# A change to a kernel

A Trainium2 kernel in raw Bass. Each change is traced through the code before it is run; then its result is given, and at the end why.

## The inputs

From the reference program:

~~~python
kernel_name = 'mk_rec_standalone_d1_rec_r8_1f0f46'
_drawn_inputs = setup_inputs
def setup_inputs(seed: int=0):
    np.random.seed(seed)
    _w = jnp.asarray
    def _rec_inputs():
        import jax
        import jax.numpy as jnp
        _rk = jax.random.key(seed)
        r_hist_items = -0.000161372 + 0.999968 * jax.random.normal(jax.random.fold_in(_rk, 1), (512, 200, 128), jnp.float32)
        r_hist_mask = jax.random.bernoulli(jax.random.fold_in(_rk, 2), 0.5013, (512, 200))
        r_hist_age_hours = jax.random.uniform(jax.random.fold_in(_rk, 3), (512, 200), jnp.float32, 0.0, 168)
        r_hist_popularity = jax.random.uniform(jax.random.fold_in(_rk, 4), (512, 200), jnp.float32, 0.0, 0.999999)
        return (r_hist_items, r_hist_mask, r_hist_age_hours, r_hist_popularity)
    r_hist_items, r_hist_mask, r_hist_age_hours, r_hist_popularity = _rec_inputs()
    def _L0_rec_setup():
        import jax, jax.numpy as jnp
        import numpy as np
        B, T, D = (512, 200, 128)
        K_SHORT = 5
        key = jax.random.key(seed)
        ks = jax.random.split(key, 8)
        hist_items = jax.random.normal(ks[0], (B, T, D), dtype=jnp.float32)
        hist_mask = jax.random.randint(ks[1], (B, T), 0, 2).astype(bool)
        hist_mask = hist_mask.at[:, 0].set(True)
        hist_age_hours = jax.random.uniform(ks[2], (B, T), dtype=jnp.float32) * 168.0
        hist_popularity = jax.random.uniform(ks[3], (B, T), dtype=jnp.float32)
        s = 1.0 / float(np.sqrt(D))
        Wq = jax.random.normal(ks[4], (D, D), dtype=jnp.float32) * s
        Wk = jax.random.normal(ks[5], (D, D), dtype=jnp.float32) * s
        Wv = jax.random.normal(ks[6], (D, D), dtype=jnp.float32) * s
        gate_w = jax.random.normal(ks[7], (1, 2), dtype=jnp.float32) * 0.5
        gate_b = jnp.zeros((1,), dtype=jnp.float32)
        ln_gamma = jnp.ones((D,), dtype=jnp.float32)
        ln_beta = jnp.zeros((D,), dtype=jnp.float32)
        decay_alpha = jnp.asarray(0.05, dtype=jnp.float32)
        return {'hist_items': hist_items, 'hist_mask': hist_mask, 'hist_age_hours': hist_age_hours, 'hist_popularity': hist_popularity, 'Wq': Wq, 'Wk': Wk, 'Wv': Wv, 'gate_w': gate_w, 'gate_b': gate_b, 'ln_gamma': ln_gamma, 'ln_beta': ln_beta, 'decay_alpha': decay_alpha}
    _L0_rec_all = _L0_rec_setup()
    _L0_rec_in = {k: v for k, v in _L0_rec_all.items() if k in ('Wq', 'Wk', 'Wv', 'gate_w', 'gate_b', 'ln_gamma', 'ln_beta', 'decay_alpha')}
    del _L0_rec_all
    return {'r_hist_items': r_hist_items, 'r_hist_mask': r_hist_mask, 'r_hist_age_hours': r_hist_age_hours, 'r_hist_popularity': r_hist_popularity, 'L0_rec_Wq': _L0_rec_in['Wq'], 'L0_rec_Wk': _L0_rec_in['Wk'], 'L0_rec_Wv': _L0_rec_in['Wv'], 'L0_rec_gate_w': _L0_rec_in['gate_w'], 'L0_rec_gate_b': _L0_rec_in['gate_b'], 'L0_rec_ln_gamma': _L0_rec_in['ln_gamma'], 'L0_rec_ln_beta': _L0_rec_in['ln_beta'], 'L0_rec_decay_alpha': _L0_rec_in['decay_alpha']}
def setup_inputs(seed=0):
    import zlib
    import numpy as np
    out = dict(_drawn_inputs(seed))
    spreads = {'L0_rec_ln_gamma': (1.0, 0.2), 'L0_rec_ln_beta': (0.0, 0.1)}
    factors = {'r_hist_popularity': 64.0, 'L0_rec_gate_w': 8.0}
    for name, (base, spread) in spreads.items():
        noise = np.random.default_rng([zlib.crc32(name.encode()), seed]).standard_normal(out[name].shape)
        drawn = base * np.exp(spread * noise) if base else spread * noise
        out[name] = jnp.asarray(drawn.astype(out[name].dtype))
    for name, factor in factors.items():
        out[name] = (out[name] * factor).astype(out[name].dtype)
    return out
~~~

## The kernel

This version passes the check below. Parts that the changes do not touch are left out, as marked.

~~~python
import concourse.bass as bass
from concourse import mybir
from concourse.alu_op_type import AluOpType as ALU
from contextlib import ExitStack
F32 = mybir.dt.float32
U8 = mybir.dt.uint8
I32 = mybir.dt.int32
U32 = mybir.dt.uint32
ACT = mybir.ActivationFunctionType
AX = mybir.AxisListType
NUSER, NITEM, D = 512, 200, 128
P = 128
LAST = 5
PU = 8
ROWS = NITEM // PU
TU = P // PU
NTILE = NUSER // TU
PAIR = 2
NPAIR = NTILE // PAIR
GP = 4
NGROUP = NPAIR // GP
SLOTS = 10
PROWS = PAIR * ROWS
CG = 4
LONE_ROW_AFTER = ROWS // 2 - CG
PUSERS = PAIR * TU
SLOTS_OF_GROUP = GP * PAIR
MEAN_AT = 2 * D
WX_BEHIND = 6
LEAD = 7
LAST_TILE = NTILE - 1
ROWS_AHEAD = 4
LAST_PAIR = NPAIR - 1
FIRST_LONE = NTILE - 2 * PAIR
KEPT_AT, FIRST_KEPT = 8, 4
HALF = 12
LATE_PAIRS = 2
BIG, FLOOR, TINY = 3.0e38, -1.0e38, 1e-12
Q32 = 32
SCALE = float(D) ** -0.5
DOTS, DOTS_LAST, MORE_DOTS = 17, 21, range(2, 7)
GPROD = ROWS - DOTS
POOL_IOTA = 6
POOL_CONSTANTS = 20
POOL_SPREAD = 23
HALVES = GP // PAIR
FIRST_FOLD = WX_BEHIND + 2 * PAIR
BLOCKS = P // Q32
GATE_STEP = 4
ST_AT = 2 * Q32
DVE_BANKS = 3
GROUP_ROWS = GP * PROWS
POOL_OWN = 3
BUSY_FIRST, BUSY_LEAD, BUSY_LAST = 13, (6, 8, 7, 2, 3, 3), {NTILE - 4: 6}
def build(nc, items, mask, age, pop, Wq, Wk, Wv, gate_w, gate_b, gamma, beta, decay_alpha, out):
    items_t = items.rearrange("u t d -> (u t d)").rearrange("(g p n) -> g p n", p=P, n=ROWS * D)
    items_rows = items.rearrange("u t d -> (u t) d")
# ... lines 58 to 61 left out
    with ctx:
        def sb(name, shape, dt=F32):
            return ctx.enter_context(nc.sbuf_tensor(name, shape, dt))
        def bank(name):
            return ctx.enter_context(nc.psum_tensor(name, [P, 512], F32))
        def sem(name):
            return ctx.enter_context(nc.semaphore(name))
# ... lines 69 to 91 left out
        st = sb("st", [P, 5, NGROUP])
        soft, tiny = sb("soft", [P, 8]), sb("tiny", [P, 1])
        stay_ = sb("stay", [P, NGROUP])
        junk_v = sb("junk_v", [P, PAIR, DOTS_LAST, D])
        first_row = sb("first_row", [P, NGROUP], U32)
        user0 = sb("user0", [P, NGROUP])
        taken = sb("taken", [P, LAST, D])
        lw = sb("lw", [P, NGROUP, LAST])
        short = sb("short", [P, D])
# ... lines 101 to 105 left out
        mean_p = sb("mean_p", [P, PAIR, TU, PU])
        query = sb("query", [P, 2, PAIR, D])
        gprod = sb("gprod", [P, PAIR, GPROD * D])
        score = sb("score", [P, 2, PAIR, ROWS])
        kept = sb("kept", [P, 2, PAIR, ROWS + 1])
        pmax, pmax_t = sb("pmax", [P, Q32]), sb("pmax_t", [P, Q32])
        numax = sb("numax", [P, Q32 // PU])
        nmax_p = sb("nmax_p", [P, 2, Q32])
        ex = sb("ex", [P, PAIR, ROWS])
        wsum = sb("wsum", [P, GP * PAIR])
        wsum_blk = sb("wsum_blk", [P, GP * PAIR, TU])
        wx = sb("wx", [P, 2, PAIR, 2 * D])
# ... lines 118 to 128 left out
        hide_v, at = ps_dve[:, 0:GROUP_ROWS], GROUP_ROWS
# ... lines 130 to 148 left out
        short_part = sem("short_part")
# ... lines 150 to 154 left out
        mean_done, mean_copied = sem("mean_done"), sem("mean_copied")
        query_done, query_ready = sem("query_done"), sem("query_ready")
        gprod_ready = sem("gprod_ready")
        dots_done, gsums_done = sem("dots_done"), sem("gsums_done")
        kept_ready, pmax_ready, pmax_turned = sem("kept_ready"), sem("pmax_ready"), sem("pmax_turned")
        numax_ready, nmax_ready = sem("numax_ready"), sem("nmax_ready")
        exp_done, pblk_ready, last_block_ready = sem("exp_done"), sem("pblk_ready"), sem("last_block_ready")
        wx_done, wx_copied, wx_folded = sem("wx_done"), sem("wx_copied"), sem("wx_folded")
        half_copied, att_turned = sem("half_copied"), sem("att_turned")
        wsum_ready, den_done, rden_ready, scale_ready = (
            sem("wsum_ready"), sem("den_done"), sem("rden_ready"), sem("scale_ready"))
        att_t_ready, long_done = sem("att_t_ready"), sem("long_done")
        user_ready, bn_ready, mv_ready, var_ready = sem("user_ready"), sem("bn_ready"), sem("mv_ready"), sem("var_ready")
# ... lines 168 to 171 left out
        def steps(step, last_step, first=0):
            for s in range(first, last_step + 1):
                step(s // GP, s % GP)
        def slots(slot, first=0):
            for n in range(first, NTILE + WX_BEHIND + 3):
                slot(n)
        def tile(n):
            return 0 <= n < NTILE
        def query_slot(n):
            return n if n < LEAD else n + 1
        def dots_of(n):
            return DOTS_LAST if n == LAST_TILE or n in MORE_DOTS else DOTS
        def masked_blocks(n):
            return n + 1 if n < PAIR else n // PAIR + PAIR
        def weighted_blocks(n):
            return n // PAIR + 1 if n < FIRST_LONE else FIRST_LONE // PAIR + 1 + n - FIRST_LONE
        def at(s, t):
            return (s * PAIR + t) % SLOTS
# ... lines 190 to 194 left out
        def has(s, back, n=NPAIR):
            return 0 <= s - back < n
        def sum_bank(s, t):
            return ps_acc[2 * (s * PAIR + t) % 3]
# ... lines 199 to 241 left out
        def _(pool):
# ... lines 243 to 258 left out
            def build_pblk(n, tiles=PAIR):
                s, t = divmod(n, PAIR)
                pool.wait_ge(exp_done, n + tiles)
                if n >= 2 * PAIR:
                    pool.wait_ge(wx_done, n - 2 * PAIR + tiles)
                nc.gpsimd.tensor_tensor(pblk[:, s % 2, t:t + tiles, :, :].rearrange("p t r u -> p (t r) u"),
                                        own[:, :].unsqueeze(1).broadcast_to([P, tiles * ROWS, TU]),
                                        ex[:, t:t + tiles, :].rearrange("p t r -> p (t r)").unsqueeze(2).broadcast_to(
                                            [P, tiles * ROWS, TU]), ALU.mult).then_inc(pblk_ready, 1)
            def products(n):
                s, t = divmod(n, PAIR)
# ... lines 270 to 276 left out
            def inverse_deviation(q):
                pool.wait_ge(var_ready, q + 1)
                nc.gpsimd.tensor_tensor(rstd[:, :], vare[:, :], half[:, :], ALU.pow).then_inc(rstd_ready, 1)
# ... lines 280 to 308 left out
            def gather(g):
                if has(g, 1):
                    pool.wait_ge(short_part, g * LAST)
                nc.gpsimd.indirect_dma_start(
                    out=taken[:, :, :].rearrange("p i d -> p (i d)"), out_offset=None, in_=items_rows,
                    in_offset=bass.IndirectOffsetOnAxis(ap=first_row[:, g:g + 1], axis=0)).then_inc(gathered, 16)
            def slot(n):
                g, i = divmod(n, SLOTS_OF_GROUP)
                w = n - WX_BEHIND + 1
                if w == LAST_TILE - 1:
                    build_pblk(w, 1)
                elif tile(w) and w % PAIR == 0 and w < FIRST_LONE:
                    build_pblk(w)
                if i == 0 and has(g, 2, NGROUP):
                    inverse_deviation(g - 2)
                if tile(n + 2) and n % PAIR == 0:
                    build_mblk(n + 2)
                if n == 2:
                    add_decay()
# ... lines 328 to 338 left out
                    gather_context(2 * n + 1)
                if n == LEAD - 1:
                    gather(0)
                if i == 6 and 0 < g < NGROUP:
                    gather(g)
            def gather_context(j):
                q, (dst, src) = j // 2, ((pop_taken, pop_rows), (age_taken, age_rows))[j % 2]
                nc.gpsimd.indirect_dma_start(
                    out=dst[:, q, :], out_offset=None, in_=src,
                    in_offset=bass.IndirectOffsetOnAxis(ap=first_row[:, q:q + 1], axis=0)).then_inc(last_gathered, 16)
# ... lines 349 to 351 left out
        def _(pe):
# ... lines 353 to 370 left out
            def keep_busy(dst, count):
                turned = own_rows[:, :, :].rearrange("p c u -> p (c u)")
                for _ in range(count):
                    nc.tensor.matmul(dst, turned, turned, start=True, stop=True)
# ... lines 375 to 377 left out
            def make_query(s, t):
                pe.wait_ge(mean_copied, s * PAIR + t + 1)
                if not has(s, 1):
                    pe.wait_ge(wqk_ready, 1)
                if has(s, 1):
                    pe.wait_ge(dots_done, (s - 1) * PAIR + t + 1)
                nc.tensor.matmul(c_query[t], mean_p[:, t, :, :].rearrange("p u c -> p (u c)"), wqk[:, :],
                                 start=True, stop=True).then_inc(query_done, 1)
# ... lines 386 to 402 left out
            def turn_half(half):
                c = half % HALVES * PAIR * PUSERS
                pe.wait_ge(half_copied, half + 1)
                if half == 0:
                    pe.wait_ge(pool_setup, POOL_SPREAD)
                nc.tensor.matmul(ps_group[:, c:c + PAIR * PUSERS], att_half[:, half % HALVES, :],
                                 gather_users[:, :, :, :].rearrange("p b t u -> p (b t u)"), start=True, stop=True
                                 ).then_inc(att_turned, 1)
# ... lines 411 to 429 left out
            def sum_weights(g):
                pe.wait_ge(wsum_ready, g)
                if g == 1:
                    pe.wait_ge(gate_ready, 1)
                nc.tensor.matmul(ps_fin[:, 0:1], wsum_blk[:, :, :].rearrange("p t u -> p (t u)"), ones[:, :],
                                 start=True, stop=True).then_inc(den_done, 1)
            def make_long(g):
                pe.wait_ge(att_t_ready, g)
                pe.wait_ge(rden_ready, g)
                nc.tensor.matmul(ps_fin[:, 256:384], att_t[:, :], wv_t[:, :], start=True, stop=True).then_inc(long_done, 1)
            def slot(n):
                g, i = divmod(n, SLOTS_OF_GROUP)
                w = n - WX_BEHIND
                if tile(n):
                    masked_sums(n)
                if n < NTILE and n >= FIRST_FOLD and (n - FIRST_FOLD) % (2 * PAIR) == 0:
                    fold_half((n - FIRST_FOLD) // (2 * PAIR))
                if i == SLOTS_OF_GROUP - 1 and 0 < g < NGROUP:
                    pe.wait_ge(half_copied, g * HALVES)
                    turn_half((g - 1) * HALVES)
                    turn_half((g - 1) * HALVES + 1)
                if n == 0:
                    pe.wait_ge(ld_weights, 32)
                    nc.tensor.matmul(ps_group[:, 0:D], wq[:, :], wk[:, :], start=True, stop=True).then_inc(wqk_done, 1)
                early = n < 2 * WX_BEHIND
                if early and tile(n - 1) and query_slot(n - 1) == n:
                    make_query(*divmod(n - 1, PAIR))
                if tile(w):
# ... lines 458 to 463 left out
                    make_mean(*divmod(n, PAIR))
                if tile(n) and query_slot(n) == n:
                    make_query(*divmod(n, PAIR))
                if n == NTILE + 3:
                    fold_half(HALVES * NGROUP - 2)
                if n == NTILE + 5:
                    turn_half(HALVES * NGROUP - 2)
                    fold_half(HALVES * NGROUP - 1)
                if n == NTILE + 6:
                    turn_half(HALVES * NGROUP - 1)
                if i == 4 and 0 < g < NGROUP:
                    sum_weights(g)
                if i == 7 and 0 < g:
                    make_long(g)
                if n < len(BUSY_LEAD):
                    keep_busy(ps_group[:, D:2 * D], BUSY_LEAD[n])
                if n == 5:
                    pe.wait_ge(ld_wv, 16)
                    nc.tensor.transpose(ps_group[:, 0:D], wv[:, :], ident[:, :]).then_inc(wv_turned, 1)
            pe.wait_ge(pool_setup, POOL_OWN + 1)
            keep_busy(ps_group[:, D:2 * D], BUSY_FIRST)
            pe.wait_ge(pool_setup, POOL_CONSTANTS)
# ... lines 486 to 491 left out
        def _(act):
            def sum_products(n, a, b):
                s, t = divmod(n, PAIR)
                if a == 0:
                    if has(s, 2):
                        act.wait_ge(kept_ready, s - 1)
                    act.wait_ge(gprod_ready, s * PAIR + t + 1)
                for r in range(a, b):
                    src = gprod[:, t, r * D:(r + 1) * D]
                    at_row = dots_of(n) + r
                    ins = nc.scalar.activation(src, src, ACT.Copy, accum_out=score[:, s % 2, t, at_row:at_row + 1])
                if b == ROWS - dots_of(n):
                    ins.then_inc(gsums_done, 1)
            def copy_sums(n):
                s, t = divmod(n, PAIR)
                act.wait_ge(sum_done, s * PAIR + t + 1)
                if has(s, 1):
                    act.wait_ge(mean_done, (s - 1) * PAIR + t + 1)
                nc.scalar.activation(sums[:, t, :], sum_bank(s, t)[:, 0:D], ACT.Copy,
                                     scale=rcnt_rows[:, bass.ds(s * PAIR + t, 1)]).then_inc(sum_copied, 1)
            def copy_weighted(n):
                s, t = divmod(n, PAIR)
                if has(s, 2):
                    act.wait_ge(wx_folded, s // PAIR)
                act.wait_ge(wx_done, s * PAIR + t + 1)
                nc.scalar.activation(wx[:, s % 2, t, :], wx_bank(s, t)[:, 0:2 * D], ACT.Copy).then_inc(wx_copied, 1)
# ... lines 518 to 522 left out
            def copy_query(n):
                s, t = divmod(n, PAIR)
                act.wait_ge(query_done, s * PAIR + t + 1)
                if has(s, 2):
                    act.wait_ge(gprod_ready, (s - 2) * PAIR + t + 1)
                nc.scalar.activation(query[:, s % 2, t, :], c_query[t], ACT.Copy).then_inc(query_ready, 1)
            def exponential(n):
                s, t = divmod(n, PAIR)
                act.wait_ge(nmax_ready, s + 1 + (t if s == LAST_PAIR else 0))
                if has(s, 1):
                    act.wait_ge(pblk_ready, weighted_blocks((s - 1) * PAIR + t))
                if s % GP == 0 and has(s, 1) and t == 0:
                    act.wait_ge(wsum_ready, s // GP)
                i = (s % GP) * PAIR + t
                nc.scalar.activation(ex[:, t, :], kept[:, s % 2, t, 0:ROWS], ACT.Exp, bias=nmax_p[:, s % 2, t:t + 1],
                                     accum_out=wsum[:, i:i + 1]).then_inc(exp_done, 1)
            def log_decay():
                act.wait_ge(alpha_ready, 1)
                act.wait_ge(ld_age_s, 16 * BLOCKS)
                nc.scalar.activation(decay_s[:, :], decay_s[:, :], ACT.Exp, scale=soft[:, 5:6]).then_inc(decay_exp, 1)
                act.wait_ge(decay_exp, 1)
                act.wait_ge(tiny_ready, 1)
                nc.scalar.activation(decay_s[:, :], decay_s[:, :], ACT.Ln, bias=tiny[:, :]).then_inc(decay_ln, 1)
# ... lines 546 to 548 left out
            def copy_att(g):
                act.wait_ge(att_turned, g * HALVES)
                nc.scalar.activation(att_t[:, :], ps_group[:, 0:P], ACT.Copy).then_inc(att_t_ready, 1)
            def copy_half(half):
                at_d = 2 * D + D * (half % HALVES)
                if half >= HALVES:
                    act.wait_ge(att_turned, half - HALVES + 1)
                act.wait_ge(wx_folded, half + 1)
                nc.scalar.activation(att_half[:, half % HALVES, :], ps_group[:, at_d:at_d + D], ACT.Copy).then_inc(half_copied, 1)
            def lead_slot(n):
                copy_sums(n)
                copy_mean(n)
                copy_query(n)
                if n == 2:
                    log_decay()
                if n == 2 * PAIR:
                    exponential(0)
                    exponential(1)
                if tile(n - 1):
                    sum_products(n - 1, 0, ROWS - dots_of(n - 1))
            def slot(n):
                w = n - WX_BEHIND - 1
                if n < LEAD:
                    lead_slot(n)
                    return
                if n == NTILE + 1:
                    sum_products(n - 3, ROWS_AHEAD, GPROD)
                    exponential(n - 5)
                    exponential(n - 4)
                if n == NTILE + 2:
                    sum_products(LAST_TILE, 0, ROWS - DOTS_LAST)
                if n == NTILE + 3:
                    exponential(LAST_TILE - 1)
                if n == NTILE + 5:
                    copy_half(HALVES * NGROUP - 2)
                    exponential(LAST_TILE)
                if tile(w) and n != NTILE + 2:
                    copy_weighted(w)
                if n > LEAD and n % (2 * PAIR) == 2 * PAIR - 1 and n <= NTILE:
                    copy_half(n // (2 * PAIR) - 2)
                if n == NTILE + 7:
                    copy_half(HALVES * NGROUP - 1)
                    copy_att(NGROUP)
                if tile(n - 1) and query_slot(n - 1) == n:
                    copy_mean(n - 1)
                if n > LEAD + 1 and n <= NTILE and tile(n - 3) and dots_of(n - 3) == DOTS:
                    sum_products(n - 3, ROWS_AHEAD, GPROD)
                if n % PAIR == 1 and n <= NTILE:
                    exponential(n - 5)
                    exponential(n - 4)
                if tile(n):
                    copy_sums(n)
                if SLOTS_OF_GROUP < n < NTILE and n % SLOTS_OF_GROUP == SLOTS_OF_GROUP - 1:
                    copy_att(n // SLOTS_OF_GROUP)
                if n == NTILE + 1:
                    copy_weighted(w + 1)
                elif n > LEAD and tile(n - 2):
                    sum_products(n - 2, 0, ROWS_AHEAD)
                if tile(n - 1) and query_slot(n - 1) == n:
                    copy_query(n - 1)
                if n == PAIR * GATE_STEP + 2:
                    exp_gate()
# ... lines 611 to 621 left out
        def _(dve):
# ... lines 623 to 627 left out
            V = nc.vector
# ... lines 629 to 712 left out
                ins.then_inc(short_part, 1)
            def group_hide(g):
                link(V.tensor_copy(hide_v, hide[:, g * GROUP_ROWS:(g + 1) * GROUP_ROWS]))
            def part(s, t):
                return (slice(0, PAIR), s + 1) if t is None else (slice(t, t + 1), s + 1 + t)
            def mask_scores(s, k, t=None):
                tiles, n = part(s, t)
                dve.wait_ge(gsums_done, s * PAIR + tiles.stop)
                dve.wait_ge(dots_done, s * PAIR + tiles.stop)
                if has(s, 2) and tiles.start == 0:
                    dve.wait_ge(exp_done, (s - 1) * PAIR)
                V.tensor_tensor(kept[:, s % 2, tiles, 0:ROWS], score[:, k % 2, tiles, :],
                                hide_v[:, (k % GP) * PROWS:(k % GP + 1) * PROWS].rearrange("p (t r) -> p t r", t=PAIR)[:, tiles, :],
                                ALU.add).then_inc(kept_ready, 1)
            def partition_max(s, t=None):
                tiles, n = part(s, t)
                dve.wait_ge(kept_ready, n)
                V.tensor_reduce(pmax[:, tiles], kept[:, s % 2, tiles, :], AX.X, ALU.max
                                ).then_inc(pmax_ready, 1)
            def turn_max(s, t=None):
                tiles, n = part(s, t)
                dve.wait_ge(pmax_ready, n)
                V.transpose(pmax_t[:, :], pmax[:, :]).then_inc(pmax_turned, 1)
            def user_max(s, t=None):
                tiles, n = part(s, t)
                dve.wait_ge(pmax_turned, n)
                V.tensor_reduce(numax[:, :], pmax_t[:, :].rearrange("p (u c) -> p u c", c=PU), AX.X, ALU.max, negate=True
                                ).then_inc(numax_ready, 1)
            def turn_user_max(s, t=None):
                tiles, n = part(s, t)
                dve.wait_ge(numax_ready, n)
                if t == 1:
                    dve.wait_ge(exp_done, s * PAIR + 1)
                V.transpose(nmax_p[:, s % 2, :].rearrange("p (u c) -> p u c", c=PU),
                            numax[:, :].unsqueeze(2).broadcast_to([P, Q32 // PU, PU])).then_inc(nmax_ready, 1)
            def user_maxima(s, k, i, t):
                if i == 0:
                    mask_scores(s, k, t)
                if i == 2:
                    partition_max(s, t)
                if i == 4:
                    turn_max(s, t)
                if i == 6:
                    user_max(s, t)
                if i == 8:
                    turn_user_max(s, t)
            def last_block():
                dve.wait_ge(exp_done, NTILE)
                dve.wait_ge(wx_done, NTILE - 2 * PAIR)
                V.tensor_tensor(pblk[:, LAST_PAIR % 2, PAIR - 1, :, :], own_v.unsqueeze(1).broadcast_to([P, ROWS, TU]),
                                ex[:, PAIR - 1, :].unsqueeze(2).broadcast_to([P, ROWS, TU]), ALU.mult
                                ).then_inc(last_block_ready, 1)
            def lay_out_sums(s):
                dve.wait_ge(exp_done, (s - 1) * PAIR)
                V.tensor_tensor(wsum_blk[:, :, :], own_v.unsqueeze(1).broadcast_to([P, GP * PAIR, TU]),
                                wsum[:, :].unsqueeze(2).broadcast_to([P, GP * PAIR, TU]), ALU.mult
                                ).then_inc(wsum_ready, 1)
            def dots(s, k, t, a, b):
                if a == 0:
                    dve.wait_ge(query_ready, s * PAIR + t + 1)
                for r in range(a, b):
                    ins = V.scalar_tensor_tensor(out=junk_v[:, t, r, :], in0=x[:, at(s, t), r * D:(r + 1) * D],
                                                 scalar=1.0, in1=c_query[t], op0=ALU.mult, op1=ALU.mult,
                                                 accum_out=score[:, k % 2, t, r:r + 1])
                if a < b == dots_of(s * PAIR + t):
                    ins.then_inc(dots_done, 1)
            def finish_scales(g):
                dve.wait_ge(den_done, g)
                V.reciprocal(rden_v, ps_fin[:, 0:1]).then_inc(rden_ready, 1)
# ... lines 782 to 804 left out
            def finish_scale(g):
                dve.wait_ge(rstd_ready, g)
                dve.wait_ge(centred_ready, g)
                V.scalar_tensor_tensor(out=y[:, bass.ds(g - 1, 1), :].rearrange("p q d -> p (q d)"), in0=user_v,
                                       scalar=rstd[:, :], in1=bet[:, :], op0=ALU.mult, op1=ALU.add
                                       ).then_inc(y_ready, 1)
            def step(g, k):
                s = g * GP + k
                fin = has(g, 1, NGROUP)
                if s == GATE_STEP:
                    setup_gate()
                for i in range(dots_of(s * PAIR - 1)):
                    if i == (1 if g < NGROUP else DOTS - 3) and k == 0 and has(g, 2, NGROUP):
                        finish_scale(g - 1)
                    if i == DOTS - 2 and k == 1 and fin and has(s, 0):
                        lay_out_sums(s)
                    if 2 < i < 3 + LAST and k == 2 and fin and has(s, 0):
                        short_term(g - 1, i - 3)
                    if s - 1 == LAST_PAIR:
                        user_maxima(s - 1, k - 1, i - FIRST_KEPT, 0)
                    if 0 <= s - 2 < LATE_PAIRS:
                        user_maxima(s - 2, k - 2, i - FIRST_KEPT, None)
                    if has(s, 1):
                        dots(s - 1, k - 1, 1, i, i + 1)
                if s == 3:
# ... lines 830 to 832 left out
                if s > 1 and k == 1 and has(s, 1):
                    group_hide(g)
                parts = {}
                if k == 3 and fin:
                    parts = {2: finish_user, 3: finish_stats, 4: finish_moments, 5: finish_variance, 14: finish_centre}
                    if g == NGROUP:
                        parts[15] = finish_scale
                if k == 2 and fin:
                    parts = {3: finish_scales}
                for i in range(dots_of(s * PAIR)):
                    if has(s, 1) and s - 1 >= LATE_PAIRS:
                        user_maxima(s - 1, k - 1, i - KEPT_AT, 1 if s - 1 == LAST_PAIR else None)
                        if i == KEPT_AT + 8:
                            if not has(s, 0) and fin and k == 0:
                                last_block()
                                for j in range(LAST):
                                    if j == LAST - 2:
                                        lay_out_sums(s + 1)
                                    short_term(g - 1, j)
                    if i in parts:
                        parts[i](g)
                    if has(s, 0):
                        dots(s, k, 0, i, i + 1)
                if s == 1:
                    setup_hide()
                    group_hide(0)
            for unused in ps_acc:
# ... lines 860 to 877 left out
def kernel(**inputs):
# ... lines 879 to 885 left out
    for name in names:
        a = _np.ascontiguousarray(inputs[name])
        arrays[f"in_{name}_dram"] = a
        args.append(nc.dram_tensor(f"in_{name}_dram", a.shape, mybir.dt.from_np(a.dtype), kind="ExternalInput").ap())
    out = nc.dram_tensor("out_dram", (NUSER, D), F32, kind="ExternalOutput").ap()
# ... lines 891 to 894 left out
~~~

## The check

Each version is built for the chip and then run in the instruction-level simulator with its race detector on. The run must end, and the outputs must be finite and agree with the reference within bounds. A version can fail by a data race, a semaphore race, a deadlock, NaN or inf, wrong values, a read of memory that it has not written, or a refusal by the build. The simulator fills memory that was never written with NaN and refuses most reads of bytes that still belong to an earlier tile. The race detector takes semaphore waits and drains, with what follows from them, as order. Queue order serves between TensorE's matmuls and transposes, except in the row-tile case below; on another engine it does not order a compute instruction's write after an earlier compute instruction's read, whatever the distance. It also counts as data races, when nothing orders them, two engines on one PSUM bank and 32-partition quadrant, reads included; two matmuls from different row tiles of one tiling mode into one bank and quadrant; and two Pool instructions in which different Q7 cores both read or both write the same 16 partitions, the cores being counted from each operand's start partition. A wait on an engine's compute instruction covers its earlier compute instructions. Most reads of SBUF or PSUM bytes last written under another tensor's name are refused, padding included.

## Change 1, to the kernel above

~~~diff
--- before.py
+++ after.py
@@ -19,25 +19,27 @@
 NPAIR = NTILE // PAIR
 GP = 4
 NGROUP = NPAIR // GP
-SLOTS = 10
+SLOTS = 11
 PROWS = PAIR * ROWS
 CG = 4
 LONE_ROW_AFTER = ROWS // 2 - CG
 PUSERS = PAIR * TU
 SLOTS_OF_GROUP = GP * PAIR
 MEAN_AT = 2 * D
-WX_BEHIND = 6
+WX_BEHIND = 8
 LEAD = 7
 LAST_TILE = NTILE - 1
 ROWS_AHEAD = 4
 LAST_PAIR = NPAIR - 1
 FIRST_LONE = NTILE - 2 * PAIR
-KEPT_AT, FIRST_KEPT = 8, 4
+KEPT_AT, FIRST_KEPT, QUERY_AHEAD = 8, 4, 12
 HALF = 12
-LATE_PAIRS = 2
+QUAD = 2 * PAIR
+QUADS = (NPAIR - 2) // 2
 BIG, FLOOR, TINY = 3.0e38, -1.0e38, 1e-12
 Q32 = 32
 SCALE = float(D) ** -0.5
+RING, BLOCK = 12, 4
 DOTS, DOTS_LAST, MORE_DOTS = 17, 21, range(2, 7)
 GPROD = ROWS - DOTS
 POOL_IOTA = 6
@@ -51,7 +53,7 @@
 DVE_BANKS = 3
 GROUP_ROWS = GP * PROWS
 POOL_OWN = 3
-BUSY_FIRST, BUSY_LEAD, BUSY_LAST = 13, (6, 8, 7, 2, 3, 3), {NTILE - 4: 6}
+BUSY_FIRST, BUSY_LEAD, BUSY_LAST = 13, (6, 8, 7, 2, 3, 3, 3, 3), {NTILE - 4: 6}
 def build(nc, items, mask, age, pop, Wq, Wk, Wv, gate_w, gate_b, gamma, beta, decay_alpha, out):
     items_t = items.rearrange("u t d -> (u t d)").rearrange("(g p n) -> g p n", p=P, n=ROWS * D)
     items_rows = items.rearrange("u t d -> (u t) d")
@@ -92,7 +94,7 @@
         st = sb("st", [P, 5, NGROUP])
         soft, tiny = sb("soft", [P, 8]), sb("tiny", [P, 1])
         stay_ = sb("stay", [P, NGROUP])
-        junk_v = sb("junk_v", [P, PAIR, DOTS_LAST, D])
+        junk_v = sb("junk_v", [P, RING, D])
         first_row = sb("first_row", [P, NGROUP], U32)
         user0 = sb("user0", [P, NGROUP])
         taken = sb("taken", [P, LAST, D])
@@ -106,12 +108,12 @@
         mean_p = sb("mean_p", [P, PAIR, TU, PU])
         query = sb("query", [P, 2, PAIR, D])
         gprod = sb("gprod", [P, PAIR, GPROD * D])
-        score = sb("score", [P, 2, PAIR, ROWS])
-        kept = sb("kept", [P, 2, PAIR, ROWS + 1])
+        score = sb("score", [P, GP, PAIR, ROWS])
+        kept = sb("kept", [P, 2, QUAD, ROWS + 1])
         pmax, pmax_t = sb("pmax", [P, Q32]), sb("pmax_t", [P, Q32])
         numax = sb("numax", [P, Q32 // PU])
         nmax_p = sb("nmax_p", [P, 2, Q32])
-        ex = sb("ex", [P, PAIR, ROWS])
+        ex = sb("ex", [P, QUAD, ROWS])
         wsum = sb("wsum", [P, GP * PAIR])
         wsum_blk = sb("wsum_blk", [P, GP * PAIR, TU])
         wx = sb("wx", [P, 2, PAIR, 2 * D])
@@ -155,7 +157,7 @@
         mean_done, mean_copied = sem("mean_done"), sem("mean_copied")
         query_done, query_ready = sem("query_done"), sem("query_ready")
         gprod_ready = sem("gprod_ready")
-        dots_done, gsums_done = sem("dots_done"), sem("gsums_done")
+        dots_done, gsums_done, junk_written = sem("dots_done"), sem("gsums_done"), sem("junk_written")
         kept_ready, pmax_ready, pmax_turned = sem("kept_ready"), sem("pmax_ready"), sem("pmax_turned")
         numax_ready, nmax_ready = sem("numax_ready"), sem("nmax_ready")
         exp_done, pblk_ready, last_block_ready = sem("exp_done"), sem("pblk_ready"), sem("last_block_ready")
@@ -173,7 +175,7 @@
             for s in range(first, last_step + 1):
                 step(s // GP, s % GP)
         def slots(slot, first=0):
-            for n in range(first, NTILE + WX_BEHIND + 3):
+            for n in range(first, NTILE + WX_BEHIND + 4):
                 slot(n)
         def tile(n):
             return 0 <= n < NTILE
@@ -181,6 +183,20 @@
             return n if n < LEAD else n + 1
         def dots_of(n):
             return DOTS_LAST if n == LAST_TILE or n in MORE_DOTS else DOTS
+        def dots_ahead(n):
+            return sum(dots_of(m) for m in range(n))
+        def block_written(b):
+            ends = [dots_ahead(n + 1) for n in range(NTILE)]
+            end = (b + 1) * BLOCK
+            if end in ends:
+                return dots_done, ends.index(end) + 1
+            return junk_written, sum((c + 1) * BLOCK not in ends for c in range(b + 1))
+        def unit_of(s):
+            return s // 2 if s < 2 * QUADS else s - QUADS
+        def unit_first(u):
+            return QUAD * u if u <= QUADS else LAST_PAIR * PAIR
+        def unit_tiles(u):
+            return QUAD if u < QUADS else PAIR
         def masked_blocks(n):
             return n + 1 if n < PAIR else n // PAIR + PAIR
         def weighted_blocks(n):
@@ -263,7 +279,7 @@
                     pool.wait_ge(wx_done, n - 2 * PAIR + tiles)
                 nc.gpsimd.tensor_tensor(pblk[:, s % 2, t:t + tiles, :, :].rearrange("p t r u -> p (t r) u"),
                                         own[:, :].unsqueeze(1).broadcast_to([P, tiles * ROWS, TU]),
-                                        ex[:, t:t + tiles, :].rearrange("p t r -> p (t r)").unsqueeze(2).broadcast_to(
+                                        ex[:, n % QUAD:n % QUAD + tiles, :].rearrange("p t r -> p (t r)").unsqueeze(2).broadcast_to(
                                             [P, tiles * ROWS, TU]), ALU.mult).then_inc(pblk_ready, 1)
             def products(n):
                 s, t = divmod(n, PAIR)
@@ -317,10 +333,15 @@
                 w = n - WX_BEHIND + 1
                 if w == LAST_TILE - 1:
                     build_pblk(w, 1)
-                elif tile(w) and w % PAIR == 0 and w < FIRST_LONE:
+                elif tile(w) and w % PAIR == 0 and w < FIRST_LONE - PAIR:
                     build_pblk(w)
-                if i == 0 and has(g, 2, NGROUP):
+                if n == NTILE:
+                    build_pblk(FIRST_LONE - PAIR)
+                if i == 4 and has(g, 2, NGROUP) and g < NGROUP:
                     inverse_deviation(g - 2)
+                if n >= NTILE + WX_BEHIND:
+                    if n < NTILE + WX_BEHIND + 2:
+                        inverse_deviation(n - NTILE - WX_BEHIND + 2)
                 if tile(n + 2) and n % PAIR == 0:
                     build_mblk(n + 2)
                 if n == 2:
@@ -339,8 +360,8 @@
                     gather_context(2 * n + 1)
                 if n == LEAD - 1:
                     gather(0)
-                if i == 6 and 0 < g < NGROUP:
-                    gather(g)
+                if i == 0 and has(g, 2, NGROUP - 1):
+                    gather(g - 1)
             def gather_context(j):
                 q, (dst, src) = j // 2, ((pop_taken, pop_rows), (age_taken, age_rows))[j % 2]
                 nc.gpsimd.indirect_dma_start(
@@ -431,6 +452,8 @@
                 pe.wait_ge(wsum_ready, g)
                 if g == 1:
                     pe.wait_ge(gate_ready, 1)
+                else:
+                    pe.wait_ge(user_ready, g - 1)
                 nc.tensor.matmul(ps_fin[:, 0:1], wsum_blk[:, :, :].rearrange("p t u -> p (t u)"), ones[:, :],
                                  start=True, stop=True).then_inc(den_done, 1)
             def make_long(g):
@@ -442,16 +465,16 @@
                 w = n - WX_BEHIND
                 if tile(n):
                     masked_sums(n)
-                if n < NTILE and n >= FIRST_FOLD and (n - FIRST_FOLD) % (2 * PAIR) == 0:
+                if n <= NTILE and n >= FIRST_FOLD and (n - FIRST_FOLD) % (2 * PAIR) == 0:
                     fold_half((n - FIRST_FOLD) // (2 * PAIR))
-                if i == SLOTS_OF_GROUP - 1 and 0 < g < NGROUP:
-                    pe.wait_ge(half_copied, g * HALVES)
-                    turn_half((g - 1) * HALVES)
-                    turn_half((g - 1) * HALVES + 1)
+                if i == 1 and 1 < g <= NGROUP:
+                    pe.wait_ge(half_copied, (g - 1) * HALVES)
+                    turn_half((g - 2) * HALVES)
+                    turn_half((g - 2) * HALVES + 1)
                 if n == 0:
                     pe.wait_ge(ld_weights, 32)
                     nc.tensor.matmul(ps_group[:, 0:D], wq[:, :], wk[:, :], start=True, stop=True).then_inc(wqk_done, 1)
-                early = n < 2 * WX_BEHIND
+                early = n < QUERY_AHEAD
                 if early and tile(n - 1) and query_slot(n - 1) == n:
                     make_query(*divmod(n - 1, PAIR))
                 if tile(w):
@@ -464,19 +487,24 @@
                     make_mean(*divmod(n, PAIR))
                 if tile(n) and query_slot(n) == n:
                     make_query(*divmod(n, PAIR))
-                if n == NTILE + 3:
+                if n == NTILE + 5:
                     fold_half(HALVES * NGROUP - 2)
-                if n == NTILE + 5:
+                if n == NTILE + 7:
                     turn_half(HALVES * NGROUP - 2)
                     fold_half(HALVES * NGROUP - 1)
-                if n == NTILE + 6:
+                if n == NTILE + 8:
                     turn_half(HALVES * NGROUP - 1)
                 if i == 4 and 0 < g < NGROUP:
                     sum_weights(g)
-                if i == 7 and 0 < g:
-                    make_long(g)
-                if n < len(BUSY_LEAD):
+                if i == 1 and 1 < g <= NGROUP:
+                    make_long(g - 1)
+                if n == NTILE + 10:
+                    make_long(NGROUP)
+                if n < LEAD - 1:
                     keep_busy(ps_group[:, D:2 * D], BUSY_LEAD[n])
+                elif n < len(BUSY_LEAD):
+                    pe.wait_ge(mean_copied, n)
+                    keep_busy(wx_bank(*divmod(n - WX_BEHIND, PAIR))[:, 3 * D:4 * D], BUSY_LEAD[n])
                 if n == 5:
                     pe.wait_ge(ld_wv, 16)
                     nc.tensor.transpose(ps_group[:, 0:D], wv[:, :], ident[:, :]).then_inc(wv_turned, 1)
@@ -493,13 +521,13 @@
             def sum_products(n, a, b):
                 s, t = divmod(n, PAIR)
                 if a == 0:
-                    if has(s, 2):
-                        act.wait_ge(kept_ready, s - 1)
+                    if has(s, GP):
+                        act.wait_ge(kept_ready, unit_of(s - GP) + 1)
                     act.wait_ge(gprod_ready, s * PAIR + t + 1)
                 for r in range(a, b):
                     src = gprod[:, t, r * D:(r + 1) * D]
                     at_row = dots_of(n) + r
-                    ins = nc.scalar.activation(src, src, ACT.Copy, accum_out=score[:, s % 2, t, at_row:at_row + 1])
+                    ins = nc.scalar.activation(src, src, ACT.Copy, accum_out=score[:, s % GP, t, at_row:at_row + 1])
                 if b == ROWS - dots_of(n):
                     ins.then_inc(gsums_done, 1)
             def copy_sums(n):
@@ -528,13 +556,15 @@
                 nc.scalar.activation(query[:, s % 2, t, :], c_query[t], ACT.Copy).then_inc(query_ready, 1)
             def exponential(n):
                 s, t = divmod(n, PAIR)
-                act.wait_ge(nmax_ready, s + 1 + (t if s == LAST_PAIR else 0))
-                if has(s, 1):
-                    act.wait_ge(pblk_ready, weighted_blocks((s - 1) * PAIR + t))
+                u = unit_of(s)
+                j = n - unit_first(u)
+                act.wait_ge(nmax_ready, u + 1 + (t if s == LAST_PAIR else 0))
+                if n >= QUAD:
+                    act.wait_ge(pblk_ready, weighted_blocks(n - QUAD))
                 if s % GP == 0 and has(s, 1) and t == 0:
                     act.wait_ge(wsum_ready, s // GP)
                 i = (s % GP) * PAIR + t
-                nc.scalar.activation(ex[:, t, :], kept[:, s % 2, t, 0:ROWS], ACT.Exp, bias=nmax_p[:, s % 2, t:t + 1],
+                nc.scalar.activation(ex[:, n % QUAD, :], kept[:, u % 2, j, 0:ROWS], ACT.Exp, bias=nmax_p[:, u % 2, j:j + 1],
                                      accum_out=wsum[:, i:i + 1]).then_inc(exp_done, 1)
             def log_decay():
                 act.wait_ge(alpha_ready, 1)
@@ -561,9 +591,6 @@
                 copy_query(n)
                 if n == 2:
                     log_decay()
-                if n == 2 * PAIR:
-                    exponential(0)
-                    exponential(1)
                 if tile(n - 1):
                     sum_products(n - 1, 0, ROWS - dots_of(n - 1))
             def slot(n):
@@ -577,32 +604,30 @@
                     exponential(n - 4)
                 if n == NTILE + 2:
                     sum_products(LAST_TILE, 0, ROWS - DOTS_LAST)
-                if n == NTILE + 3:
+                if n == NTILE + 4:
                     exponential(LAST_TILE - 1)
-                if n == NTILE + 5:
+                if n == NTILE + 7:
+                    exponential(LAST_TILE)
                     copy_half(HALVES * NGROUP - 2)
-                    exponential(LAST_TILE)
-                if tile(w) and n != NTILE + 2:
+                if tile(w):
                     copy_weighted(w)
-                if n > LEAD and n % (2 * PAIR) == 2 * PAIR - 1 and n <= NTILE:
-                    copy_half(n // (2 * PAIR) - 2)
-                if n == NTILE + 7:
+                if n > FIRST_FOLD and (n - FIRST_FOLD) % (2 * PAIR) == 1 and n <= NTILE + 1:
+                    copy_half((n - FIRST_FOLD) // (2 * PAIR))
+                if n == NTILE + 9:
                     copy_half(HALVES * NGROUP - 1)
                     copy_att(NGROUP)
                 if tile(n - 1) and query_slot(n - 1) == n:
                     copy_mean(n - 1)
                 if n > LEAD + 1 and n <= NTILE and tile(n - 3) and dots_of(n - 3) == DOTS:
                     sum_products(n - 3, ROWS_AHEAD, GPROD)
-                if n % PAIR == 1 and n <= NTILE:
-                    exponential(n - 5)
-                    exponential(n - 4)
+                if n % QUAD == QUAD - 1 and n <= NTILE:
+                    for m in range(n - 7, n - 3):
+                        exponential(m)
                 if tile(n):
                     copy_sums(n)
-                if SLOTS_OF_GROUP < n < NTILE and n % SLOTS_OF_GROUP == SLOTS_OF_GROUP - 1:
-                    copy_att(n // SLOTS_OF_GROUP)
-                if n == NTILE + 1:
-                    copy_weighted(w + 1)
-                elif n > LEAD and tile(n - 2):
+                if SLOTS_OF_GROUP + 1 < n <= NTILE + 1 and n % SLOTS_OF_GROUP == 1:
+                    copy_att(n // SLOTS_OF_GROUP - 1)
+                if n > LEAD and tile(n - 2) and n <= NTILE:
                     sum_products(n - 2, 0, ROWS_AHEAD)
                 if tile(n - 1) and query_slot(n - 1) == n:
                     copy_query(n - 1)
@@ -713,54 +738,57 @@
                 ins.then_inc(short_part, 1)
             def group_hide(g):
                 link(V.tensor_copy(hide_v, hide[:, g * GROUP_ROWS:(g + 1) * GROUP_ROWS]))
-            def part(s, t):
-                return (slice(0, PAIR), s + 1) if t is None else (slice(t, t + 1), s + 1 + t)
-            def mask_scores(s, k, t=None):
-                tiles, n = part(s, t)
-                dve.wait_ge(gsums_done, s * PAIR + tiles.stop)
-                dve.wait_ge(dots_done, s * PAIR + tiles.stop)
-                if has(s, 2) and tiles.start == 0:
-                    dve.wait_ge(exp_done, (s - 1) * PAIR)
-                V.tensor_tensor(kept[:, s % 2, tiles, 0:ROWS], score[:, k % 2, tiles, :],
-                                hide_v[:, (k % GP) * PROWS:(k % GP + 1) * PROWS].rearrange("p (t r) -> p t r", t=PAIR)[:, tiles, :],
+            def part(u, t):
+                return (slice(0, unit_tiles(u)), u + 1) if t is None else (slice(t, t + 1), u + 1 + t)
+            def mask_scores(u, t=None):
+                tiles, n = part(u, t)
+                first = unit_first(u)
+                s, p = first // PAIR, unit_tiles(u) // PAIR
+                dve.wait_ge(gsums_done, first + tiles.stop)
+                dve.wait_ge(dots_done, first + tiles.stop)
+                if u > 1 and tiles.start == 0:
+                    dve.wait_ge(exp_done, unit_first(u - 1))
+                V.tensor_tensor(kept[:, u % 2, tiles, 0:ROWS],
+                                score[:, s % GP:s % GP + p, :, :].rearrange("p s t r -> p (s t) r")[:, tiles, :],
+                                hide_v[:, (s % GP) * PROWS:(s % GP + p) * PROWS].rearrange("p (t r) -> p t r", r=ROWS)[:, tiles, :],
                                 ALU.add).then_inc(kept_ready, 1)
-            def partition_max(s, t=None):
-                tiles, n = part(s, t)
+            def partition_max(u, t=None):
+                tiles, n = part(u, t)
                 dve.wait_ge(kept_ready, n)
-                V.tensor_reduce(pmax[:, tiles], kept[:, s % 2, tiles, :], AX.X, ALU.max
+                V.tensor_reduce(pmax[:, tiles], kept[:, u % 2, tiles, :], AX.X, ALU.max
                                 ).then_inc(pmax_ready, 1)
-            def turn_max(s, t=None):
-                tiles, n = part(s, t)
+            def turn_max(u, t=None):
+                tiles, n = part(u, t)
                 dve.wait_ge(pmax_ready, n)
                 V.transpose(pmax_t[:, :], pmax[:, :]).then_inc(pmax_turned, 1)
-            def user_max(s, t=None):
-                tiles, n = part(s, t)
+            def user_max(u, t=None):
+                tiles, n = part(u, t)
                 dve.wait_ge(pmax_turned, n)
                 V.tensor_reduce(numax[:, :], pmax_t[:, :].rearrange("p (u c) -> p u c", c=PU), AX.X, ALU.max, negate=True
                                 ).then_inc(numax_ready, 1)
-            def turn_user_max(s, t=None):
-                tiles, n = part(s, t)
+            def turn_user_max(u, t=None):
+                tiles, n = part(u, t)
                 dve.wait_ge(numax_ready, n)
                 if t == 1:
-                    dve.wait_ge(exp_done, s * PAIR + 1)
-                V.transpose(nmax_p[:, s % 2, :].rearrange("p (u c) -> p u c", c=PU),
+                    dve.wait_ge(exp_done, LAST_TILE)
+                V.transpose(nmax_p[:, u % 2, :].rearrange("p (u c) -> p u c", c=PU),
                             numax[:, :].unsqueeze(2).broadcast_to([P, Q32 // PU, PU])).then_inc(nmax_ready, 1)
-            def user_maxima(s, k, i, t):
+            def user_maxima(u, i, t):
                 if i == 0:
-                    mask_scores(s, k, t)
+                    mask_scores(u, t)
                 if i == 2:
-                    partition_max(s, t)
+                    partition_max(u, t)
                 if i == 4:
-                    turn_max(s, t)
+                    turn_max(u, t)
                 if i == 6:
-                    user_max(s, t)
+                    user_max(u, t)
                 if i == 8:
-                    turn_user_max(s, t)
+                    turn_user_max(u, t)
             def last_block():
                 dve.wait_ge(exp_done, NTILE)
                 dve.wait_ge(wx_done, NTILE - 2 * PAIR)
                 V.tensor_tensor(pblk[:, LAST_PAIR % 2, PAIR - 1, :, :], own_v.unsqueeze(1).broadcast_to([P, ROWS, TU]),
-                                ex[:, PAIR - 1, :].unsqueeze(2).broadcast_to([P, ROWS, TU]), ALU.mult
+                                ex[:, LAST_TILE % QUAD, :].unsqueeze(2).broadcast_to([P, ROWS, TU]), ALU.mult
                                 ).then_inc(last_block_ready, 1)
             def lay_out_sums(s):
                 dve.wait_ge(exp_done, (s - 1) * PAIR)
@@ -770,12 +798,18 @@
             def dots(s, k, t, a, b):
                 if a == 0:
                     dve.wait_ge(query_ready, s * PAIR + t + 1)
+                n = s * PAIR + t
                 for r in range(a, b):
-                    ins = V.scalar_tensor_tensor(out=junk_v[:, t, r, :], in0=x[:, at(s, t), r * D:(r + 1) * D],
+                    j = dots_ahead(n) + r
+                    if j % BLOCK == 0 and j >= RING:
+                        dve.wait_ge(*block_written(j // BLOCK - RING // BLOCK))
+                    ins = V.scalar_tensor_tensor(out=junk_v[:, j % RING, :], in0=x[:, at(s, t), r * D:(r + 1) * D],
                                                  scalar=1.0, in1=c_query[t], op0=ALU.mult, op1=ALU.mult,
-                                                 accum_out=score[:, k % 2, t, r:r + 1])
-                if a < b == dots_of(s * PAIR + t):
-                    ins.then_inc(dots_done, 1)
+                                                 accum_out=score[:, k % GP, t, r:r + 1])
+                    if r == dots_of(n) - 1:
+                        ins.then_inc(dots_done, 1)
+                    elif j % BLOCK == BLOCK - 1:
+                        ins.then_inc(junk_written, 1)
             def finish_scales(g):
                 dve.wait_ge(den_done, g)
                 V.reciprocal(rden_v, ps_fin[:, 0:1]).then_inc(rden_ready, 1)
@@ -813,17 +847,16 @@
                 fin = has(g, 1, NGROUP)
                 if s == GATE_STEP:
                     setup_gate()
+                finished = has(g, 2, NGROUP) and g < NGROUP
                 for i in range(dots_of(s * PAIR - 1)):
-                    if i == (1 if g < NGROUP else DOTS - 3) and k == 0 and has(g, 2, NGROUP):
+                    if i == 1 and k == 2 and finished:
                         finish_scale(g - 1)
                     if i == DOTS - 2 and k == 1 and fin and has(s, 0):
                         lay_out_sums(s)
-                    if 2 < i < 3 + LAST and k == 2 and fin and has(s, 0):
+                    if 2 < i < 3 + LAST and k == 3 and fin and has(s, 0):
                         short_term(g - 1, i - 3)
                     if s - 1 == LAST_PAIR:
-                        user_maxima(s - 1, k - 1, i - FIRST_KEPT, 0)
-                    if 0 <= s - 2 < LATE_PAIRS:
-                        user_maxima(s - 2, k - 2, i - FIRST_KEPT, None)
+                        user_maxima(unit_of(s - 1), i - FIRST_KEPT, 0)
                     if has(s, 1):
                         dots(s - 1, k - 1, 1, i, i + 1)
                 if s == 3:
@@ -833,15 +866,13 @@
                 if s > 1 and k == 1 and has(s, 1):
                     group_hide(g)
                 parts = {}
-                if k == 3 and fin:
+                if k == 1 and finished:
                     parts = {2: finish_user, 3: finish_stats, 4: finish_moments, 5: finish_variance, 14: finish_centre}
-                    if g == NGROUP:
-                        parts[15] = finish_scale
                 if k == 2 and fin:
                     parts = {3: finish_scales}
                 for i in range(dots_of(s * PAIR)):
-                    if has(s, 1) and s - 1 >= LATE_PAIRS:
-                        user_maxima(s - 1, k - 1, i - KEPT_AT, 1 if s - 1 == LAST_PAIR else None)
+                    if has(s, 1) and s > 1 and (s % 2 == 0 or s > 2 * QUADS):
+                        user_maxima(unit_of(s - 1), i - KEPT_AT, 1 if s - 1 == LAST_PAIR else None)
                         if i == KEPT_AT + 8:
                             if not has(s, 0) and fin and k == 0:
                                 last_block()
@@ -850,9 +881,13 @@
                                         lay_out_sums(s + 1)
                                     short_term(g - 1, j)
                     if i in parts:
-                        parts[i](g)
+                        parts[i](g - 1 if k == 1 else g)
                     if has(s, 0):
                         dots(s, k, 0, i, i + 1)
+                if g == NGROUP and k % 2 == 1:
+                    group = NGROUP - 1 if k == 1 else NGROUP
+                    for finish in (finish_user, finish_stats, finish_moments, finish_variance, finish_centre, finish_scale):
+                        finish(group)
                 if s == 1:
                     setup_hide()
                     group_hide(0)
~~~

### Trace

1. Inventory, in diff order.
   - Constants: SLOTS 11, WX_BEHIND 8, QUERY_AHEAD 12, QUAD 4, QUADS 7, RING 12, BLOCK 4, and two more BUSY_LEAD entries.
   - Buffers: `junk_v`, `score`, `kept` and `ex` are reshaped, and semaphore `junk_written` is new.
   - Helpers: slot count to NTILE+WX_BEHIND+4, `dots_ahead`, `block_written`, and the `unit_*` functions.
   - Pool: `ex` index, pair 26 at slot 32, later `inverse_deviation` and `gather`.
   - PE: `user_ready` wait, shifted folds, turns and `make_long`, and filler matmuls into `wx_bank`.
   - ACT: four-deep `score` and `ex`, exponentials in fours, shifted copies.
   - DVE: maxima per unit, the junk ring, `short_term` at k=3, and the finishing work two steps later.

2. Space. One more x slot of 25*128*4 adds 12,800 bytes per partition. `junk_v` falls from 21,504 to 6,144. `score` adds 400, `kept` 416 and `ex` 200. The net is -1,544, so it shrinks.

3. Does the junk ring wait on the right instruction? Tile ends are 17, 34, 55, 76, 97, 118, 139, 156 and onward by 17, then 568. At j=12 the wait is for block 0, `junk_written` 1, posted at j=3. Block 18 ends at 76, the end of tile 3, so it returns `dots_done` 4, and the `if`/`elif` posts exactly that one. The last end, 568, is handled the same way. A slot's previous writer is always three blocks back and is waited for. This closes.

4. Units. `unit_of` gives 0..6 for pairs 0..13, then 7 and 8, with first tiles 28 and 30. Unit 0 runs in step 2, unit 6 in step 14, unit 7 in step 15, and unit 8 in two parts in step 16. The kept/nmax counts reach 8 after unit 7 and 9, 10 for unit 8. `exponential(30)` and `exponential(31)` ask for 9 and 10. Every four-tile unit stays inside a group, and `group_hide(g)` at k=1 follows the previous group's last unit at k=0. The counts agree.

5. Can a maxima buffer be overwritten early? Unit u writes `kept[:, u % 2]` after `exp_done >= unit_first(u - 1)`, which covers unit u-2 (u=8: 28 exponentials). `nmax_p` is covered by the same wait, and for t=1 by `exp_done` 31. `numax` and `pmax` are DVE to DVE, and later waits on `junk_written` or `dots_done` cover their earlier readers. `score` slot s%4 is released to ACT by `kept_ready` of pair s-4; DVE itself waited for it in `partition_max`. The transpose puts tile j in column j, matching `nmax_p[..., j:j+1]`.

6. `ex[n % 4]` is rewritten after `pblk_ready >= weighted_blocks(n - 4)`: tile 4 needs 1, tile 28 needs 13, tile 31 needs 14. Pool builds pairs 0..24 at slots 7..31 and pair 26 at slot 32. The lines that build 28 and 29 are left out. The exponentials run 0..3 at slot 7 through 24..27 at slot 31, then 28, 29 at 33, 30 at 36 and 31 at 39. None is missed.

7. Is there a cycle? ACT slot 4u+7 needs DVE step 2u+2. That step needs tile 4u+3's sums (ACT slot 4u+6) and query 4u+4 (slot 4u+5). Pool slot 4u+7 needs those exponentials, and ACT's earlier work needs earlier products and blocks. At the tail, fold 6 at PE 37 needs weighted copies up to ACT 36. ACT 39 issues `exponential(31)` before waiting on tile 30's matmuls. DVE then builds the last block, and PE 39 can run tile 31 and fold 7. No cycle shows in the printed lines; `x_wait`, `load` and `weighted_sums` are left out.

8. PSUM. `sum_bank` rotates as 2n mod 3, while WX_BEHIND moves from 6 to 8, which shifts the rotation if `wx_bank` depends only on its tile. `wx_bank` is left out, so this stays open and carries no verdict. The new filler at slots 6 and 7 waits `mean_copied` n; its bank cannot be named either.

9. Gathers. `has(g, 2, NGROUP-1)` gives slots 16, 24 and 32 for gathers 1, 2 and 3, each waiting for `short_part` 5, 10, 15. Those come from steps 7, 11 and 15. `taken` is safe.

10. Finishing moves. `ps_fin` column 0 now waits for `user_ready` g-1, and `rden_v` for group g is written at step 4g+2. `finish_user(g)` now runs at 4g+5, before the next `finish_scales` at 4g+6. That holds for 3 as well: 17 before 18. `inverse_deviation` runs at slots 20, 28, 40 and 41; step 10's `finish_scale(1)` needs only slot 20.

11. The other quantity carried to the finish is the short-term sum. The buffer is `short = sb("short", [P, D])`, one row with no group index. Who overwrites it between production and use?
    - Group 0: `short_term(0, ...)` at step 7, `finish_user(1)` at step 9, next `short_term(1, ...)` at step 11. This is in order.
    - Group 1: step 11, finished at 13, next at 15. This is in order.
    - Group 2: `short_term(2, ...)` at step 15, and the finish is no longer in step 15. `finished` is false at g=4, so it comes from `group = NGROUP - 1 if k == 1 else NGROUP`, that is `finish_user(3)` at step 17.
    - Group 3: in step 16, at i = KEPT_AT + 8, the unchanged block issues `short_term(g - 1, j)` with g=4, for j=0..4.

12. So all five parts of group 3 are issued before `finish_user(3)`. Before the change the order was `short_term(2)` at step 14, `finish_user(3)` at 15, `short_term(3)` at 16. Could a semaphore restore it? DVE's stream is one program order, and no wait can move step 17's instruction ahead of step 16's. `gather(3)` at Pool slot 32 needs only `short_part` 15, so it does not stall that block.

13. Would the result be finite? `short` was written, by the last of five ordered parts, with group 3's rows and `lw`. The third group's 128 users would then receive the fourth group's short-term vector, finite and wrong. The bodies of `short_term` and `finish_user` are left out. The one short-vector buffer printed has no group index, and a different destination is the one way out.

14. Weighing. The ring, unit counts, `ex` and `score` depths and tail order close on printed waits. The bank rotation stays unknown. The strongest finding is the reversed order of `short_term(3)` at step 16 and `finish_user(3)` at step 17 on the single `short`, present on every schedule and ordered, so it would appear as values rather than a race. The forecast is finite wrong values in output rows of the third group.

Verdict before the run: it gives wrong values (chance of passing: 32 in 100).

### Result

The version failed with a data race.

~~~text
RaceCondition: Single-core race (core 0)
READ(short) without proper synchronization with prior op WRITE(short) which is DVE instruction #712, but this READ is only synchronized with DVE instructions through #711.
Prior Instruction I-4025 : DVE TensorScalarPtr wait:S[short_part]>=19 out=[dt.float32@short_set:[[128, 128], [1, 128]]] in=[dt.float32@taken_set+512:[[640, 128], [1, 128]], dt.float32@lw_set+19:[[20, 128], [5, 1]], dt.float32@ps_dve_set+200:[[512, 128], [1, 128]]] op0=AluOpType.mult reverse0=False op1=AluOpType.add reverse1=False apply_transpose=False is_tensor_scalar_addr=False is_scalar_tensor_tensor=True is_tensor_tensor_scan=False negate_second_output=False  update:S[short_part]++1
Current Instruction I-4029 : DVE TensorScalarPtr wait:S[scale_ready]>=3 out=[dt.float32@ps_dve_set+328:[[512, 128], [1, 128]]] in=[dt.float32@ps_fin_set+256:[[512, 128], [1, 128]], dt.float32@long_scale_set:[[1, 128], [1, 1]], dt.float32@short_set:[[128, 128], [1, 128]]] op0=AluOpType.mult reverse0=False op1=AluOpType.add reverse1=False apply_transpose=False is_tensor_scalar_addr=False is_scalar_tensor_tensor=True is_tensor_tensor_scan=False negate_second_output=False  update:S[user_ready]++1
~~~

## Trying a fix

Steps 11 and 12 found this reversal. Prior write I-4025, which waits `short_part` 19, is the last part of `short_term(3)`; current read I-4029, which waits `scale_ready` 3, is `finish_user(3)`. The repair must issue that read before the last part overwrites `short`.

~~~diff
--- before.py
+++ after.py
@@ -877,4 +877,5 @@
                             if not has(s, 0) and fin and k == 0:
                                 last_block()
+                                finish_user(g - 1)
                                 for j in range(LAST):
                                     if j == LAST - 2:
@@ -887,5 +888,7 @@
                 if g == NGROUP and k % 2 == 1:
                     group = NGROUP - 1 if k == 1 else NGROUP
-                    for finish in (finish_user, finish_stats, finish_moments, finish_variance, finish_centre, finish_scale):
+                    if k == 3:
+                        finish_user(group)
+                    for finish in (finish_stats, finish_moments, finish_variance, finish_centre, finish_scale):
                         finish(group)
                 if s == 1:
~~~

`finish_user(3)` now precedes all five parts. The last part waits `short_part` 19, an instruction after the read, so the overwrite is ordered. Each group is still finished once. `make_long(3)` at PE 33 needs nothing later than ACT 33, while `last_block` already waits for `exp_done` 32, so no cycle appears. The remaining risk is a fault in the tail or in the left-out banks that this race hid. Chance of passing: 77 in 100.

The patched version passed the check.

The run confirms that reading the third group's vector before `short_term(3)` clears the report with correct values; the patched version was not run on a chip. It cures the fault; `short_term(3)` now queues behind `finish_user(3)`'s waits. The cause says "must issue", but a second `short` buffer would do too, with likely edits in left-out bodies. The PE 33 claim partly guesses at left-out `fold_half` and at the left-out weighted sums.

## Why change 1 failed

The checker's rule decides: on DVE only semaphore waits and drains, with what follows from them, count as order. The last part itself posts the twentieth `short_part` increment, and nothing before the read waits for 20. Before the change, step 15 read the vector and step 16 replaced it. Adding a wait for 20 would only remove the race report and leave the third group's values wrong.

A chip would be harmed (not run). Even with that write fully landed, the third group's finish would take the fourth group's short vector. The Trainium skill adds, on its VectorE page, that a Vector read-after-write without a semaphore can be stale, though one intervening op removed that in its measurement.

The trace in hindsight. Steps 11 to 13 found the reversed order on the single `short`, the true origin. Step 14 went wrong by calling the pair "present on every schedule and ordered, so it would appear as values rather than a race". It carried over step 12's "DVE's stream is one program order" as if issue order were completion order, and never asked which wait covers the last write.

The count was available: `ins.then_inc(short_part, 1)` with LAST = 5 gives 15 after group index 2 and 20 after group index 3. A finish meant for the third group has no reason to wait for more than its own group's parts, and the printed step-17 path between the loop and `finish(group)` adds no `short_part` wait.

The bank rotation that step 8 left open raised no report when the patched version passed. The other recounted numbers hold: -1,544 bytes, the ring end 568, and the unit, `exp_done` and gather counts.

To carry over. When a consumer of a single reused buffer is moved past the next group's producer, check both whose data it now reads and whether a semaphore wait or a drain covers that newer write. On the Vector engine, issue order settles neither the checker's race nor a read-after-write on the chip.
